# Order of the Pool engine's end-of-group work: the shift of y through y_new, y_mid and y_old, and the rebuild of xT

A Trainium2 kernel in raw Bass, reviewed for correctness before it was run.

## The reference

~~~python
import numpy as np
import jax
import jax.numpy as jnp
def _softmax(x, axis=-1):
    return jax.nn.softmax(x, axis=axis)
def _gelu(x):
    return jax.nn.gelu(x, approximate=True)
def _silu(x):
    return jax.nn.silu(x)
def _sigmoid(x):
    return jax.nn.sigmoid(x)
def _layernorm(x, axis=-1, eps=1e-05):
    m = jnp.mean(x, axis=axis, keepdims=True)
    v = jnp.var(x, axis=axis, keepdims=True)
    return (x - m) / jnp.sqrt(v + eps)
def _scatter_add(tgt, idx, src, axis=0):
    return tgt.at[idx].add(src)
def _segment_sum(src, seg, n):
    return jax.ops.segment_sum(src, seg, n)
kernel_name = 'mk_cond_resid_d2_seqx_r2_a05498'
def setup_inputs(seed: int=0):
    np.random.seed(seed)
    _w = jnp.asarray
    def _rec_inputs():
        import jax
        import jax.numpy as jnp
        _rk = jax.random.key(seed)
        x = -0.000125 + 0.9999 * jax.random.normal(jax.random.fold_in(_rk, 1), (32, 128, 512), jnp.float32)
        _lenS = 128 - jax.random.randint(jax.random.fold_in(_rk, 7), (32,), 0, max(1, 128 // 4) + 1, jnp.int32)
        _lenS2 = 128 - jax.random.randint(jax.random.fold_in(_rk, 8), (32,), 0, max(1, 128 // 4) + 1, jnp.int32)
        cond_1024 = -0.00493535 + 1.00056 * jax.random.normal(jax.random.fold_in(_rk, 11), (32, 512), jnp.float32)
        return (x, cond_1024)
    x, cond_1024 = _rec_inputs()
    def _L0_cond_setup():
        import jax, jax.numpy as jnp
        import numpy as np
        N, T, D, H = (64, 256, 512, 512)
        key = jax.random.key(seed)
        k1, k2, k3, k4 = jax.random.split(key, 4)
        x = jax.random.normal(k1, (N, T, D), dtype=jnp.float32)
        h0 = jax.random.normal(k2, (N, H), dtype=jnp.float32)
        Wx = jax.random.normal(k3, (D, H), dtype=jnp.float32) / np.sqrt(D)
        Wh = jax.random.normal(k4, (H, H), dtype=jnp.float32) / np.sqrt(H)
        b = jnp.zeros((H,), dtype=jnp.float32)
        return {'x': x, 'h0': h0, 'Wx': Wx, 'Wh': Wh, 'b': b}
    _L0_cond_all = _L0_cond_setup()
    _L0_cond_in = {k: v for k, v in _L0_cond_all.items() if k in ('Wx', 'Wh', 'b')}
    del _L0_cond_all
    def _L1_cond_setup():
        import jax, jax.numpy as jnp
        import numpy as np
        import math
        N, T, D, H = (64, 256, 512, 512)
        key = jax.random.key(seed)
        k1, k2, k3, k4 = jax.random.split(key, 4)
        x = jax.random.normal(k1, (N, T, D), dtype=jnp.float32)
        h0 = jax.random.normal(k2, (N, H), dtype=jnp.float32)
        Wx = jax.random.normal(k3, (D, 4 * H), dtype=jnp.float32) / math.sqrt(D)
        Wh = jax.random.normal(k4, (H, 4 * H), dtype=jnp.float32) / math.sqrt(H)
        b = jnp.zeros((4 * H,), dtype=jnp.float32)
        return {'x': x, 'h0': h0, 'Wx': Wx, 'Wh': Wh, 'b': b}
    _L1_cond_all = _L1_cond_setup()
    _L1_cond_in = {k: v for k, v in _L1_cond_all.items() if k in ('Wx', 'Wh', 'b')}
    del _L1_cond_all
    return {'x': x, 'cond_1024': cond_1024, 'L0_cond_Wx': _L0_cond_in['Wx'], 'L0_cond_Wh': _L0_cond_in['Wh'], 'L0_cond_b': _L0_cond_in['b'], 'L1_cond_Wx': _L1_cond_in['Wx'], 'L1_cond_Wh': _L1_cond_in['Wh'], 'L1_cond_b': _L1_cond_in['b']}
def reference(x, cond_1024, L0_cond_Wx, L0_cond_Wh, L0_cond_b, L1_cond_Wx, L1_cond_Wh, L1_cond_b):
    import jax
    import jax.numpy as jnp
    def _L0_cond_ref(x, h0, Wx, Wh, b):
        import jax, jax.numpy as jnp
        import numpy as np
        N, T, D, H = (64, 256, 512, 512)
        xW = jnp.einsum('ntd,dh->nth', x, Wx) + b
        xW_t = jnp.swapaxes(xW, 0, 1)
        def step(prev_h, xw):
            next_h = jnp.tanh(prev_h @ Wh + xw)
            return (next_h, next_h)
        _, h_t = jax.lax.scan(step, h0, xW_t)
        return jnp.swapaxes(h_t, 0, 1)
    def _L1_cond_ref(x, h0, Wx, Wh, b):
        import jax, jax.numpy as jnp
        import numpy as np
        import math
        N, T, D, H = (64, 256, 512, 512)
        Hdim = h0.shape[1]
        xW = jnp.einsum('ntd,dg->ntg', x, Wx) + b
        def step(carry, xw_t):
            prev_h, prev_c = carry
            a = xw_t + prev_h @ Wh
            i = jax.nn.sigmoid(a[:, :Hdim])
            f = jax.nn.sigmoid(a[:, Hdim:2 * Hdim])
            o = jax.nn.sigmoid(a[:, 2 * Hdim:3 * Hdim])
            g = jnp.tanh(a[:, 3 * Hdim:])
            next_c = f * prev_c + i * g
            next_h = o * jnp.tanh(next_c)
            return ((next_h, next_c), next_h)
        c0 = jnp.zeros_like(h0)
        _, hs = jax.lax.scan(step, (h0, c0), jnp.swapaxes(xW, 0, 1))
        return jnp.swapaxes(hs, 0, 1)
    x = x + _L0_cond_ref(x, cond_1024, L0_cond_Wx, L0_cond_Wh, L0_cond_b)
    x = x + _L1_cond_ref(x, cond_1024, L1_cond_Wx, L1_cond_Wh, L1_cond_b)
    return x
_drawn_inputs = setup_inputs
def setup_inputs(seed=0):
    import zlib
    import numpy as np
    out = dict(_drawn_inputs(seed))
    spreads = {'L0_cond_b': (0.0, 0.1), 'L1_cond_b': (0.0, 0.295)}
    factors = {}
    for name, (base, spread) in spreads.items():
        noise = np.random.default_rng([zlib.crc32(name.encode()), seed]).standard_normal(out[name].shape)
        drawn = base * np.exp(spread * noise) if base else spread * noise
        out[name] = jnp.asarray(drawn.astype(out[name].dtype))
    for name, factor in factors.items():
        out[name] = (out[name] * factor).astype(out[name].dtype)
    return out
~~~

## The kernel before

This version failed with a data race:

~~~text
RaceCondition: Single-core race (core 0)
WRITE(y_old) without proper synchronization with prior op READ(y_old) which is Pool instruction #39, but this WRITE is only synchronized with Pool instructions through #38.
Prior Instruction I-617 :  PL TensorTensor wait:S[lstm_h]>=4 out=[dt.float32@result_set+384:[[512, 128], [1, 128]]] in=[dt.float32@y_old_set+384:[[512, 128], [1, 128]], dt.float32@h_l_set:[[128, 128], [1, 128]]] op=AluOpType.add  update:S[out_step]++1
Current Instruction I-623 :  PL TensorCopy wait:S[y_new_to_mid]>=2 out=[dt.float32@y_old_set:[[512, 128], [1, 512]]] in=[dt.float32@y_mid_set:[[512, 128], [1, 512]]]  update:S[y_mid_to_old]++1
~~~

~~~python
from contextlib import ExitStack
import concourse.bass as bass
from concourse import mybir
ALU = mybir.AluOpType
ACT = mybir.ActivationFunctionType
F32 = mybir.dt.float32
F32R = mybir.dt.float32r
P = 128
TG = 4
STAGES = 5
DMA = 16
def rnn_lstm_kernel(nc, x, h0, WxR, WhR, bR, WxL, WhL, bL, out):
    B, T, D = x.shape
    H = WhR.shape[0]
    J = H // P
    G = WhL.shape[1] // H
    GU = G * P
    NG = T // TG
    assert D == H and B * J == P and TG * B == P and J == TG and GU == 512
    ctx = ExitStack()
    with ctx:
        def sb(name, shape, dt=F32):
            return ctx.enter_context(nc.sbuf_tensor(name, shape, dt))
        def bank(name):
            return ctx.enter_context(nc.psum_tensor(name, [P, 512], F32))
        def sem(name):
            return ctx.enter_context(nc.semaphore(name))
        wxl_hi = sb("wxl_hi", [P, J, G * H], F32R)
        wxl_lo = sb("wxl_lo", [P, J, G * H], F32R)
        whl = sb("whl", [P, J, G * H])
        wxr_hi = sb("wxr_hi", [P, J, H], F32R)
        wxr_lo = sb("wxr_lo", [P, J, H], F32R)
        whr = sb("whr", [P, J, H])
        bias_l = sb("bias_l", [P, J, G, P])
        bias_r = sb("bias_r", [P, H])
        ident = sb("ident", [P, P])
        x_rows = sb("x_rows", [P, D])
        xT_hi = sb("xT_hi", [P, J, P], F32R)
        xT_lo = sb("xT_lo", [P, J, P], F32R)
        xT = sb("xT", [P, J, TG, B])
        yT = sb("yT", [P, J, TG, B])
        yT_hi = sb("yT_hi", [P, J, P], F32R)
        yT_lo = sb("yT_lo", [P, J, P], F32R)
        xr_rows = sb("xr_rows", [P, H])
        xr_sliced = sb("xr_sliced", [P, TG, P])
        xl_rows = sb("xl_rows", [P, J, GU])
        xl_sliced = sb("xl_sliced", [P, TG, GU])
        x_sliced = sb("x_sliced", [P, TG, P])
        y_new = sb("y_new", [P, TG, P])
        y_mid = sb("y_mid", [P, TG, P])
        y_old = sb("y_old", [P, TG, P])
        result = sb("result", [P, TG, P])
        h0_sliced = sb("h0_sliced", [P, P])
        pre_r = sb("pre_r", [P, P])
        h_r = sb("h_r", [P, P])
        hT_r = sb("hT_r", [P, J, B])
        pre_l = sb("pre_l", [P, GU])
        gates = sb("gates", [P, GU])
        fc = sb("fc", [P, P])
        ig = sb("ig", [P, P])
        c = sb("c", [P, P])
        tanh_c = sb("tanh_c", [P, P])
        h_l = sb("h_l", [P, P])
        hT_l = sb("hT_l", [P, J, B])
        stage = [xl_rows, xl_sliced]
        ps_l = bank("ps_l")
        ps_r = bank("ps_r")
        ps_tr = bank("ps_tr")
        ps_tl = bank("ps_tl")
        ps_xt = bank("ps_xt")
        ps_xr = bank("ps_xr")
        ps_xl = [bank("ps_xl0"), bank("ps_xl1")]
        s_h0 = sem("h0_loaded")
        s_wxr = sem("wxr_loaded")
        s_whr = sem("whr_loaded")
        s_wxl = [sem("wxl_loaded0"), sem("wxl_loaded1")]
        s_whl = sem("whl_loaded")
        s_bias_r = sem("bias_r_loaded")
        s_bias_l = sem("bias_l_loaded")
        s_ident0 = sem("ident_zeroed")
        s_ident = sem("ident_ready")
        s_c0 = sem("c_zeroed")
        w_hi = sem("weights_high")
        w_split = sem("weights_split")
        x_rows_in = sem("x_rows_in")
        x_sliced_in = sem("x_sliced_in")
        x_T = sem("x_transposed")
        xT_high = sem("xT_high")
        xT_split = sem("xT_split")
        xT_whole = sem("xT_whole")
        xr_mm = sem("xr_product")
        xr_out = sem("xr_evacuated")
        xr_moved = sem("xr_moved")
        rnn_mm = sem("rnn_product")
        rnn_pre = sem("rnn_preactivation")
        rnn_h = sem("rnn_h")
        rnn_T = sem("rnn_h_transposed")
        rnn_hT = sem("rnn_hT")
        y_done = sem("y_step")
        yT_done = sem("yT_step")
        yT_high = sem("yT_high")
        yT_split = sem("yT_split")
        y_mid_ready = sem("y_new_to_mid")
        y_shift = sem("y_mid_to_old")
        xl_mm = sem("xl_product")
        xl_out = sem("xl_evacuated")
        xl_moved = sem("xl_moved")
        lstm_mm = sem("lstm_product")
        lstm_pre = sem("lstm_preactivation")
        lstm_act = sem("lstm_activation")
        lstm_fc = sem("lstm_products_of_c")
        lstm_c = sem("lstm_c")
        lstm_h = sem("lstm_h")
        lstm_T = sem("lstm_h_transposed")
        lstm_hT = sem("lstm_hT")
        out_done = sem("out_step")
        stored = sem("out_stored")
        FIRST_FULL, LAST_FULL = STAGES, NG - 2
        def schedule(eng, step):
            for n in range(FIRST_FULL):
                step(n, n)
            with eng.Fori(FIRST_FULL, LAST_FULL + 1) as n:
                step(n, FIRST_FULL)
            for n in range(LAST_FULL + 1, NG + STAGES - 1):
                step(n, n)
        def works(at, stage_of):
            return 0 <= at - stage_of < NG
        def wait(eng, s, value):
            if not (isinstance(value, int) and value <= 0):
                eng.wait_ge(s, value)
        def sliced_dram(t, first):
            v = t.rearrange("b t (j u) -> j b t u", j=J)
            return [v[j, :, bass.ds(first, TG), :] for j in range(J)]
        block = ctx.enter_context(nc.Block())
        @block.sync
        def _(sp):
            def load_x_rows(group):
                for t in range(TG):
                    src = x.rearrange("b t d -> t b d")[bass.ds(group * TG + t, 1), :, :]
                    sp.dma_start(x_rows[t * B:(t + 1) * B, :], src.rearrange("t b d -> (t b) d")).then_inc(x_rows_in, DMA)
            def load_x_sliced(group):
                for j, src in enumerate(sliced_dram(x, group * TG)):
                    sp.dma_start(x_sliced[j * B:(j + 1) * B, :, :], src).then_inc(x_sliced_in, DMA)
            def load_wxl(k):
                sp.dma_start(stage[(k + 1) % 2][:, :, :].rearrange("p a n -> p (a n)"),
                             WxL[k * P:(k + 1) * P, :]).then_inc(s_wxl[k % 2], DMA)
            def store(group):
                sp.wait_ge(out_done, TG * (group + 1))
                for j, dst in enumerate(sliced_dram(out, group * TG)):
                    sp.dma_start(dst, result[j * B:(j + 1) * B, :, :]).then_inc(stored, DMA)
            load_x_rows(0)
            for j in range(J):
                sp.dma_start(h0_sliced[j * B:(j + 1) * B, :], h0[:, j * P:(j + 1) * P]).then_inc(s_h0, DMA)
            sp.dma_start(stage[0][:, :, :], WxR.rearrange("(k p) n -> p k n", p=P)).then_inc(s_wxr, DMA)
            sp.dma_start(whr[:, :, :], WhR.rearrange("(k p) n -> p k n", p=P)).then_inc(s_whr, DMA)
            sp.dma_start(bias_r[:, :], bass.AP(tensor=bR.tensor, offset=0, ap=[[0, P], [1, H]])).then_inc(s_bias_r, DMA)
            for j in range(J):
                sp.dma_start(bias_l[:, j, :, :], bass.AP(tensor=bL.tensor, offset=j * P, ap=[[0, P], [H, G], [1, P]])
                             ).then_inc(s_bias_l, DMA)
            load_wxl(0)
            sp.wait_ge(w_split, 1)
            load_wxl(1)
            sp.dma_start(whl[:, :, :], WhL.rearrange("(k p) n -> p k n", p=P)).then_inc(s_whl, DMA)
            def body(n, at):
                if at == 2:
                    for k in (2, 3):
                        sp.wait_ge(w_split, k)
                        load_wxl(k)
                if works(at, 1):
                    wait(sp, y_done, (n - 1) * TG)
                    load_x_sliced(n - 1)
                if works(at, 3):
                    for j in range(J):
                        if j == 0 and works(at, 4):
                            sp.wait_ge(lstm_pre, 2 * TG * (n - 3))
                        if j == J - 1 and works(at, 4):
                            store(n - 4)
                        sp.wait_ge(xl_out, J * (n - 3) + j + 1)
                        for t in range(TG):
                            sp.dma_start(xl_sliced[j * B:(j + 1) * B, t, :], xl_rows[t * B:(t + 1) * B, j, :]
                                         ).then_inc(xl_moved, DMA)
                elif works(at, 4):
                    store(n - 4)
                if works(at + 1, 0):
                    sp.wait_ge(x_T, J * (n + 1))
                    load_x_rows(n + 1)
                if works(at, 1):
                    if works(at, 2):
                        sp.wait_ge(rnn_pre, TG * (n - 1))
                    sp.wait_ge(xr_out, n)
                    for t in range(TG):
                        for j in range(J):
                            sp.dma_start(xr_sliced[j * B:(j + 1) * B, t, :],
                                         xr_rows[t * B:(t + 1) * B, j * P:(j + 1) * P]).then_inc(xr_moved, DMA)
            schedule(sp, body)
            sp.wait_ge(stored, DMA * J * NG)
        def per_step(step):
            def body(n, at):
                for t in range(TG):
                    step(n, at, t)
            return body
        @block.gpsimd
        def _(pool):
            nc.gpsimd.memset(ident[:, :], 0.0).then_inc(s_ident0, 1)
            pool.wait_ge(s_ident0, 1)
            nc.gpsimd.affine_select(out=ident[:, :], in_=ident[:, :], compare_op=ALU.not_equal, fill=1.0, base=0,
                                    pattern=[[-1, P]], channel_multiplier=1).then_inc(s_ident, 1)
            def step(n, at, t):
                if works(at, 4):
                    s = (n - 4) * TG + t
                    if t == 0:
                        wait(pool, stored, DMA * J * (n - 4))
                        pool.wait_ge(y_shift, n - 3)
                    pool.wait_ge(lstm_h, s + 1)
                    nc.gpsimd.tensor_tensor(result[:, t, :], y_old[:, t, :], h_l[:, :], ALU.add).then_inc(out_done, 1)
                if works(at, 2):
                    s = (n - 2) * TG + t
                    if t == 0:
                        pool.wait_ge(x_sliced_in, DMA * J * (n - 1))
                        wait(pool, y_mid_ready, n - 2)
                    pool.wait_ge(rnn_h, s + 1)
                    nc.gpsimd.tensor_tensor(y_new[:, t, :], x_sliced[:, t, :], h_r[:, :], ALU.add).then_inc(y_done, 1)
                    if t == 0:
                        pool.wait_ge(xT_whole, n - 1)
                        wait(pool, yT_split, n - 2)
                    pool.wait_ge(rnn_hT, s + 2)
                    nc.gpsimd.tensor_tensor(yT[:, :, t, :], xT[:, :, t, :], hT_r[:, :, :], ALU.add).then_inc(yT_done, 1)
                if t == TG - 1:
                    if works(at, 3):
                        wait(pool, y_mid_ready, n - 3 + 1)
                        nc.gpsimd.tensor_copy(y_old[:, :, :], y_mid[:, :, :]).then_inc(y_shift, 1)
                    if works(at, 2):
                        pool.wait_ge(y_done, (n - 1) * TG)
                        if works(at, 3):
                            pool.wait_ge(y_shift, n - 2)
                        nc.gpsimd.tensor_copy(y_mid[:, :, :], y_new[:, :, :]).then_inc(y_mid_ready, 1)
                    if works(at, 1):
                        pool.wait_ge(xT_split, n)
                        if works(at, 2):
                            pool.wait_ge(yT_done, (n - 1) * TG)
                        nc.gpsimd.tensor_tensor(xT[:, :, :, :].rearrange("p k t b -> p (k t b)"),
                                                xT_hi[:, :, :].bitcast(F32).rearrange("p k m -> p (k m)"),
                                                xT_lo[:, :, :].bitcast(F32).rearrange("p k m -> p (k m)"),
                                                ALU.add).then_inc(xT_whole, 1)
            schedule(pool, per_step(step))
        @block.scalar
        def _(act):
            def split_high(loaded, value, src, dst):
                act.wait_ge(loaded, value)
                nc.scalar.activation(dst, src, ACT.Copy).then_inc(w_hi, 1)
            split_high(s_wxr, DMA, stage[0][:, :, :], wxr_hi[:, :, :])
            act.wait_ge(rnn_T, 1)
            nc.scalar.activation(hT_r[:, :, :].rearrange("p k b -> p (k b)"), ps_tr[:, 0:P], ACT.Copy).then_inc(rnn_hT, 1)
            def step(n, at, t):
                if works(at, 4):
                    s = (n - 4) * TG + t
                    act.wait_ge(lstm_pre, 2 * s + 1)
                    nc.scalar.activation(gates[:, 0:2 * P], pre_l[:, 0:2 * P], ACT.Sigmoid).then_inc(lstm_act, 1)
                    act.wait_ge(lstm_pre, 2 * s + 2)
                    nc.scalar.activation(gates[:, 3 * P:GU], pre_l[:, 3 * P:GU], ACT.Tanh).then_inc(lstm_act, 1)
                    nc.scalar.activation(gates[:, 2 * P:3 * P], pre_l[:, 2 * P:3 * P], ACT.Sigmoid).then_inc(lstm_act, 1)
                    act.wait_ge(lstm_c, s + 1)
                    nc.scalar.activation(tanh_c[:, :], c[:, :], ACT.Tanh).then_inc(lstm_act, 1)
                if works(at, 2):
                    s = (n - 2) * TG + t
                    act.wait_ge(rnn_pre, s + 1)
                    wait(act, y_done, s)
                    nc.scalar.activation(h_r[:, :], pre_r[:, :], ACT.Tanh).then_inc(rnn_h, 1)
                    act.wait_ge(rnn_T, s + 2)
                    wait(act, yT_done, s)
                    nc.scalar.activation(hT_r[:, :, :].rearrange("p k b -> p (k b)"), ps_tr[:, 0:P],
                                         ACT.Copy).then_inc(rnn_hT, 1)
                if at == 2:
                    split_high(s_wxl[t % 2], DMA * (t // 2 + 1), stage[(t + 1) % 2][:, :, :].rearrange("p a n -> p (a n)"),
                               wxl_hi[:, t, :])
                if t == TG - 1:
                    if works(at, 2):
                        act.wait_ge(yT_done, (n - 1) * TG)
                        if works(at, 3):
                            act.wait_ge(xl_mm, (n - 2) * J)
                        nc.scalar.activation(yT_hi[:, :, :].rearrange("p k m -> p (k m)"),
                                             yT[:, :, :, :].rearrange("p k t b -> p (k t b)"), ACT.Copy).then_inc(yT_high, 1)
                    if works(at, 0):
                        act.wait_ge(x_T, (n + 1) * J)
                        if works(at, 1):
                            act.wait_ge(xr_mm, n)
                            act.wait_ge(xT_whole, n)
                        nc.scalar.activation(xT_hi[:, :, :].rearrange("p k m -> p (k m)"), ps_xt[:, :],
                                             ACT.Copy).then_inc(xT_high, 1)
            schedule(act, per_step(step))
        @block.vector
        def _(dve):
            nc.vector.memset(c[:, :], 0.0).then_inc(s_c0, 1)
            def split_low(src, high, dst):
                return nc.vector.tensor_tensor(dst, src, high.bitcast(F32), ALU.subtract)
            dve.wait_ge(w_hi, 1)
            split_low(stage[0][:, :, :], wxr_hi[:, :, :], wxr_lo[:, :, :]).then_inc(w_split, 1)
            dve.wait_ge(rnn_hT, 1)
            nc.vector.tensor_copy(hT_l[:, :, :], hT_r[:, :, :]).then_inc(lstm_hT, 1)
            dve.wait_ge(s_bias_r, DMA)
            dve.wait_ge(s_bias_l, DMA * J)
            def step(n, at, t):
                if works(at, 4):
                    s = (n - 4) * TG + t
                    if at == 4 and t == 0:
                        dve.wait_ge(s_c0, 1)
                    if t == 0:
                        dve.wait_ge(xl_moved, DMA * J * TG * (n - 3))
                    dve.wait_ge(lstm_mm, s + 1)
                    for half in (0, 1):
                        cols = slice(half * 2 * P, (half + 1) * 2 * P)
                        nc.vector.tensor_tensor(pre_l[:, cols], ps_l[:, cols], xl_sliced[:, t, cols],
                                                ALU.add).then_inc(lstm_pre, 1)
                    dve.wait_ge(lstm_act, 4 * s + 1)
                    nc.vector.tensor_tensor(fc[:, :], gates[:, P:2 * P], c[:, :], ALU.mult).then_inc(lstm_fc, 1)
                    dve.wait_ge(lstm_act, 4 * s + 2)
                    nc.vector.tensor_tensor(ig[:, :], gates[:, 0:P], gates[:, 3 * P:GU], ALU.mult).then_inc(lstm_fc, 1)
                    dve.wait_ge(lstm_fc, 2 * s + 2)
                    nc.vector.tensor_tensor(c[:, :], fc[:, :], ig[:, :], ALU.add).then_inc(lstm_c, 1)
                if works(at, 2):
                    s = (n - 2) * TG + t
                    if t == 0:
                        dve.wait_ge(xr_moved, DMA * J * TG * (n - 1))
                    dve.wait_ge(rnn_mm, s + 1)
                    nc.vector.tensor_tensor(pre_r[:, :], ps_r[:, 0:P], xr_sliced[:, t, :], ALU.add).then_inc(rnn_pre, 1)
                if works(at, 4):
                    s = (n - 4) * TG + t
                    dve.wait_ge(lstm_act, 4 * s + 4)
                    wait(dve, out_done, s)
                    nc.vector.tensor_tensor(h_l[:, :], gates[:, 2 * P:3 * P], tanh_c[:, :], ALU.mult).then_inc(lstm_h, 1)
                    dve.wait_ge(lstm_T, s + 1)
                    nc.vector.tensor_copy(hT_l[:, :, :].rearrange("p k b -> p (k b)"), ps_tl[:, 0:P]).then_inc(lstm_hT, 1)
                if works(at, 3):
                    dve.wait_ge(xl_mm, (n - 3) * J + t + 1)
                    nc.vector.tensor_tensor(xl_rows[:, t, :], ps_xl[t % 2][:, :],
                                            bias_l[:, t, :, :].rearrange("p g u -> p (g u)"), ALU.add).then_inc(xl_out, 1)
                if at == 2:
                    dve.wait_ge(w_hi, t + 2)
                    split_low(stage[(t + 1) % 2][:, :, :].rearrange("p a n -> p (a n)"), wxl_hi[:, t, :],
                              wxl_lo[:, t, :]).then_inc(w_split, 1)
                if t == TG - 1:
                    if works(at, 1):
                        dve.wait_ge(xr_mm, n)
                        nc.vector.tensor_tensor(xr_rows[:, :], ps_xr[:, :], bias_r[:, :], ALU.add).then_inc(xr_out, 1)
                    if works(at, 2):
                        dve.wait_ge(yT_high, n - 1)
                        split_low(yT[:, :, :, :].rearrange("p k t b -> p (k t b)"),
                                  yT_hi[:, :, :].rearrange("p k m -> p (k m)"),
                                  yT_lo[:, :, :].rearrange("p k m -> p (k m)")).then_inc(yT_split, 1)
                    if works(at, 0):
                        dve.wait_ge(xT_high, n + 1)
                        split_low(ps_xt[:, :], xT_hi[:, :, :].rearrange("p k m -> p (k m)"),
                                  xT_lo[:, :, :].rearrange("p k m -> p (k m)")).then_inc(xT_split, 1)
            schedule(dve, per_step(step))
        @block.tensor
        def _(pe):
            def recurrent(ps, hT, w, cols):
                for k in range(J):
                    for j in range(J):
                        last = nc.tensor.matmul(ps[j * B:(j + 1) * B, 0:cols], hT[:, k, :], w(k, j),
                                                start=(k == 0), stop=(k == J - 1))
                return last
            def whr_slice(k, j):
                return whr[:, k, j * P:(j + 1) * P]
            def whl_slice(k, j):
                return whl[:, k, :].rearrange("p (g j u) -> p j g u", j=J, u=P)[:, j, :, :]
            def wxl_slice(w, k, j):
                return w[:, k, :].rearrange("p (g j u) -> p j g u", j=J, u=P)[:, j, :, :]
            def input_product(ps, hi, lo, w_high, w_low, k):
                nc.tensor.matmul(ps[:, :], hi, w_high, start=(k == 0), stop=False)
                nc.tensor.matmul(ps[:, :], lo, w_high, start=False, stop=False)
                return nc.tensor.matmul(ps[:, :], hi, w_low, start=False, stop=(k == J - 1))
            pe.wait_ge(s_ident, 1)
            pe.wait_ge(s_h0, DMA * J)
            nc.tensor.transpose(ps_tr[:, 0:P], h0_sliced[:, :], ident[:, :]).then_inc(rnn_T, 1)
            def step(n, at, t):
                if works(at, 4):
                    s = (n - 4) * TG + t
                    if at == 4 and t == 0:
                        pe.wait_ge(s_whl, DMA)
                    pe.wait_ge(lstm_hT, s + 1)
                    recurrent(ps_l, hT_l, whl_slice, GU).then_inc(lstm_mm, 1)
                if works(at, 2):
                    s = (n - 2) * TG + t
                    if at == 2 and t == 0:
                        pe.wait_ge(s_whr, DMA)
                    pe.wait_ge(rnn_hT, s + 1)
                    recurrent(ps_r, hT_r, whr_slice, P).then_inc(rnn_mm, 1)
                if works(at, 3):
                    if at == 3 and t == 0:
                        pe.wait_ge(w_split, 1 + J)
                    if t == 0:
                        pe.wait_ge(yT_split, n - 2)
                    if at > 3 or t >= 2:
                        pe.wait_ge(xl_out, (n - 3) * J + t - 1)
                    for k in (0, 1):
                        input_product(ps_xl[t % 2], yT_hi[:, k, :], yT_lo[:, k, :],
                                      wxl_slice(wxl_hi, k, t), wxl_slice(wxl_lo, k, t), k)
                if works(at, 2):
                    pe.wait_ge(rnn_h, s + 1)
                    nc.tensor.transpose(ps_tr[:, 0:P], h_r[:, :], ident[:, :]).then_inc(rnn_T, 1)
                if works(at, 3):
                    for k in (2, 3):
                        last = input_product(ps_xl[t % 2], yT_hi[:, k, :], yT_lo[:, k, :],
                                             wxl_slice(wxl_hi, k, t), wxl_slice(wxl_lo, k, t), k)
                    last.then_inc(xl_mm, 1)
                if works(at, 4):
                    pe.wait_ge(lstm_h, (n - 4) * TG + t + 1)
                    nc.tensor.transpose(ps_tl[:, 0:P], h_l[:, :], ident[:, :]).then_inc(lstm_T, 1)
                if works(at, 1):
                    if at == 1 and t == 0:
                        pe.wait_ge(w_split, 1)
                    if t == 0:
                        pe.wait_ge(xT_split, n)
                        wait(pe, xr_out, n - 1)
                    last = input_product(ps_xr, xT_hi[:, t, :], xT_lo[:, t, :], wxr_hi[:, t, :], wxr_lo[:, t, :], t)
                    if t == TG - 1:
                        last.then_inc(xr_mm, 1)
                if works(at, 0):
                    if t == 0:
                        pe.wait_ge(x_rows_in, DMA * TG * (n + 1))
                        wait(pe, xT_split, n)
                    nc.tensor.transpose(ps_xt[:, t * P:(t + 1) * P], x_rows[:, t * P:(t + 1) * P], ident[:, :]
                                        ).then_inc(x_T, 1)
            schedule(pe, per_step(step))
_INS = ["x", "cond_1024", "L0_cond_Wx", "L0_cond_Wh", "L0_cond_b", "L1_cond_Wx", "L1_cond_Wh", "L1_cond_b"]
def kernel(**inputs):
    import numpy as np
    import concourse.bacc as bacc
    from concourse.bass_utils import run_bass_kernel_spmd
    nc = bacc.Bacc("TRN2", target_bir_lowering=False, num_devices=1)
    arrays, args = {}, []
    for name in _INS:
        a = np.ascontiguousarray(inputs[name])
        arrays[f"in_{name}"] = a
        args.append(nc.dram_tensor(f"in_{name}", a.shape, mybir.dt.from_np(a.dtype), kind="ExternalInput").ap())
    shape = inputs["x"].shape
    out = nc.dram_tensor("out_0", shape, F32, kind="ExternalOutput").ap()
    rnn_lstm_kernel(nc, *args, out)
    r = run_bass_kernel_spmd(nc, [arrays], core_ids=[0])
    return r.results[0]["out_0"]
~~~

## The change

The kernel pipelines a tanh RNN and an LSTM over groups of four time steps, and the RNN output y passes through three buffers until the LSTM's residual add two stages later needs it. At the last step of each group the Pool engine now takes all its waits first, rebuilds xT, and then shifts y_mid into y_old and y_new into y_mid. Putting the copies last lets the waits on `y_done` and `yT_done` also cover the residual add that still reads y_old. It also takes the copies out of the path of the xT sum that the next group needs.

~~~diff
--- before.py
+++ after.py
@@ -226,23 +226,23 @@
                     pool.wait_ge(rnn_hT, s + 2)
                     nc.gpsimd.tensor_tensor(yT[:, :, t, :], xT[:, :, t, :], hT_r[:, :, :], ALU.add).then_inc(yT_done, 1)
                 if t == TG - 1:
                     if works(at, 3):
-                        wait(pool, y_mid_ready, n - 3 + 1)
-                        nc.gpsimd.tensor_copy(y_old[:, :, :], y_mid[:, :, :]).then_inc(y_shift, 1)
+                        wait(pool, y_mid_ready, n - 2)
                     if works(at, 2):
                         pool.wait_ge(y_done, (n - 1) * TG)
-                        if works(at, 3):
-                            pool.wait_ge(y_shift, n - 2)
-                        nc.gpsimd.tensor_copy(y_mid[:, :, :], y_new[:, :, :]).then_inc(y_mid_ready, 1)
                     if works(at, 1):
                         pool.wait_ge(xT_split, n)
                         if works(at, 2):
                             pool.wait_ge(yT_done, (n - 1) * TG)
                         nc.gpsimd.tensor_tensor(xT[:, :, :, :].rearrange("p k t b -> p (k t b)"),
                                                 xT_hi[:, :, :].bitcast(F32).rearrange("p k m -> p (k m)"),
                                                 xT_lo[:, :, :].bitcast(F32).rearrange("p k m -> p (k m)"),
                                                 ALU.add).then_inc(xT_whole, 1)
+                    if works(at, 3):
+                        nc.gpsimd.tensor_copy(y_old[:, :, :], y_mid[:, :, :]).then_inc(y_shift, 1)
+                    if works(at, 2):
+                        nc.gpsimd.tensor_copy(y_mid[:, :, :], y_new[:, :, :]).then_inc(y_mid_ready, 1)
             schedule(pool, per_step(step))
         @block.scalar
         def _(act):
             def split_high(loaded, value, src, dst):
~~~

## The check

The check is the build for the chip, then a run in the instruction-level simulator with its race detector on. The run must end, and the outputs must be finite and agree with the reference within bounds. The ways it can end:

A. it passes
B. a data race: two accesses to the same memory (SBUF, PSUM or DRAM) that nothing orders, a PSUM bank conflict among them
C. a semaphore race: a wait that different increments can meet, or an increment or clear that is not ordered with a wait and can change what the wait sees
D. deadlock or hang: instructions wait on each other for ever, whether the build finds the cycle, the simulator stops, or the run times out
E. NaN or inf turns up in an output or on the way
F. wrong values: finite, but they differ from the reference by more than the check allows
G. a read of memory that was never written or still holds another tile's data, or an access out of bounds
H. the build refuses the kernel: no space, an operand or instruction that the hardware rules do not allow, or a check of the builder such as low-precision accumulation
I. the chip stops the program with an error

## The review, before the run

The failed run sets the standard for ordering. Its detector does not accept Pool program order: it reported a Pool TensorCopy against an earlier Pool TensorTensor, "only synchronized with Pool instructions through #38". Knowledge is a prefix of an engine's instructions, and in this kernel it is gained through semaphore waits. The Trainium skill's GPSIMD reference likewise says that consecutive Pool instructions are no barrier between the Q7 cores.

**y_old, read by `result`, written by the shift (steady state).** At n=4, t=3 the Pool order is the result add, the y_new add, the yT add, the waits, xT, then the y_old copy. `pool.wait_ge(y_done, (n - 1) * TG)` waits for 12, which is this step's y_new add. `yT_done` at 12 is this step's yT add. Both come after the result add, so the prefix covers it and the reported pair is closed here.

**y_mid, read by the y_old copy, written by the y_mid copy.** This place deserves the least trust. The old code had `pool.wait_ge(y_shift, n - 2)` between the two copies; the new code has nothing:
`nc.gpsimd.tensor_copy(y_old[:, :, :], y_mid[:, :, :]).then_inc(y_shift, 1)`
`nc.gpsimd.tensor_copy(y_mid[:, :, :], y_new[:, :, :]).then_inc(y_mid_ready, 1)`
- Both first run in one trip at n=3, t=3. The latest Pool instruction known complete by then is the yT add, through `yT_done` >= 8.
- After it come the xT sum and the y_old copy, neither of them waited for. The second copy overwrites all 512 columns of y_mid that the first one reads.
- This is the same kind of pair as the reported one, a Pool write after a Pool read, with even less distance. The next wait on `y_shift` is in the following group.

**y_old in the drain.** At n = NG+2 = 34, stages 3 and 4 work, but stages 2 and 1 do not.
- The `y_done` and `yT_done` waits are therefore skipped. Only `wait(pool, y_mid_ready, n - 2)` remains, for 32, which was reached at n=33.
- The result add at t=3 reads y_old, and the y_old copy follows it at once.
- `lstm_h` for that step proves only the result add of t=2, through the DVE's `wait(dve, out_done, s)`. The originally reported pair is open again here.

**Checked and found safe**
- y_mid written, then read by the y_old copy: `y_mid_ready` >= n-2 counts every earlier y_mid copy, since the first is at n=2.
- y_old written, then read by `result`: `y_shift` >= n-3 at t=0, first 1 at n=4, and the increment came at n=3.
- y_new written, then copied: the `y_done` wait covers all four adds. Next overwrite: `y_mid_ready` >= n-2 at the next group's t=0.
- xT overwritten: `yT_done` covers the four Pool readers, and `xT_split` covers both inputs.
- xT_hi and xT_lo reused: ACT waits on `xr_mm` and `xT_whole`, and the DVE's low half follows `xT_high`.
- Deadlock: no added wait depends on a later Pool instruction. The copies need only earlier increments, and `xT_whole` comes no later than before.
- Semaphore counts: each semaphore touched still gets one increment per group from the same engine, so no wait becomes ambiguous.
- Shapes, dtypes, space and bounds: operands are unchanged, and the earlier version built and ran into n=4.
- Numerics: the high/low split products are untouched, and in program order the values shift correctly.

The only way to a pass would be for the detector to forgive same-engine reads followed by writes, and the earlier report shows that it does not. The n=3 pair should be met first.

Chances: A 3%, B 94%, C 0.5%, D 0.5%, E 0.3%, F 0.8%, G 0.3%, H 0.4%, I 0.2%.

Forecast: B

## The result

The version failed with a data race.

~~~text
RaceCondition: Single-core race (core 0)
WRITE(y_mid) without proper synchronization with prior op READ(y_mid) which is Pool instruction #28, but this WRITE is only synchronized with Pool instructions through #26.
Prior Instruction I-590 :  PL TensorCopy out=[dt.float32@y_old_set:[[512, 128], [1, 512]]] in=[dt.float32@y_mid_set:[[512, 128], [1, 512]]]  update:S[y_mid_to_old]++1
Current Instruction I-591 :  PL TensorCopy out=[dt.float32@y_mid_set:[[512, 128], [1, 512]]] in=[dt.float32@y_new_set:[[512, 128], [1, 512]]]  update:S[y_new_to_mid]++1
~~~

## The repair

A later version passed the same check. Against the failing version:

~~~diff
--- before.py
+++ after.py
@@ -148,6 +148,9 @@
                 sp.wait_ge(out_done, TG * (group + 1))
                 for j, dst in enumerate(sliced_dram(out, group * TG)):
                     sp.dma_start(dst, result[j * B:(j + 1) * B, :, :]).then_inc(stored, DMA)
+            def shift_old(n):
+                sp.wait_ge(y_mid_ready, DMA * (n - 2))
+                sp.dma_start(y_old[:, :, :], y_mid[:, :, :]).then_inc(y_shift, DMA)
             load_x_rows(0)
             for j in range(J):
                 sp.dma_start(h0_sliced[j * B:(j + 1) * B, :], h0[:, j * P:(j + 1) * P]).then_inc(s_h0, DMA)
@@ -173,14 +176,21 @@
                     for j in range(J):
                         if j == 0 and works(at, 4):
                             sp.wait_ge(lstm_pre, 2 * TG * (n - 3))
-                        if j == J - 1 and works(at, 4):
-                            store(n - 4)
+                        if j == J - 1:
+                            if works(at, 4):
+                                store(n - 4)
+                            shift_old(n)
                         sp.wait_ge(xl_out, J * (n - 3) + j + 1)
                         for t in range(TG):
                             sp.dma_start(xl_sliced[j * B:(j + 1) * B, t, :], xl_rows[t * B:(t + 1) * B, j, :]
                                          ).then_inc(xl_moved, DMA)
                 elif works(at, 4):
                     store(n - 4)
+                if works(at, 2):
+                    if works(at, 3):
+                        sp.wait_ge(y_shift, DMA * (n - 2))
+                    sp.wait_ge(y_done, TG * (n - 1))
+                    sp.dma_start(y_mid[:, :, :], y_new[:, :, :]).then_inc(y_mid_ready, DMA)
                 if works(at + 1, 0):
                     sp.wait_ge(x_T, J * (n + 1))
                     load_x_rows(n + 1)
@@ -210,14 +220,14 @@
                     s = (n - 4) * TG + t
                     if t == 0:
                         wait(pool, stored, DMA * J * (n - 4))
-                        pool.wait_ge(y_shift, n - 3)
+                        pool.wait_ge(y_shift, DMA * (n - 3))
                     pool.wait_ge(lstm_h, s + 1)
                     nc.gpsimd.tensor_tensor(result[:, t, :], y_old[:, t, :], h_l[:, :], ALU.add).then_inc(out_done, 1)
                 if works(at, 2):
                     s = (n - 2) * TG + t
                     if t == 0:
                         pool.wait_ge(x_sliced_in, DMA * J * (n - 1))
-                        wait(pool, y_mid_ready, n - 2)
+                        wait(pool, y_mid_ready, DMA * (n - 2))
                     pool.wait_ge(rnn_h, s + 1)
                     nc.gpsimd.tensor_tensor(y_new[:, t, :], x_sliced[:, t, :], h_r[:, :], ALU.add).then_inc(y_done, 1)
                     if t == 0:
@@ -226,10 +236,6 @@
                     pool.wait_ge(rnn_hT, s + 2)
                     nc.gpsimd.tensor_tensor(yT[:, :, t, :], xT[:, :, t, :], hT_r[:, :, :], ALU.add).then_inc(yT_done, 1)
                 if t == TG - 1:
-                    if works(at, 3):
-                        wait(pool, y_mid_ready, n - 2)
-                    if works(at, 2):
-                        pool.wait_ge(y_done, (n - 1) * TG)
                     if works(at, 1):
                         pool.wait_ge(xT_split, n)
                         if works(at, 2):
@@ -238,10 +244,6 @@
                                                 xT_hi[:, :, :].bitcast(F32).rearrange("p k m -> p (k m)"),
                                                 xT_lo[:, :, :].bitcast(F32).rearrange("p k m -> p (k m)"),
                                                 ALU.add).then_inc(xT_whole, 1)
-                    if works(at, 3):
-                        nc.gpsimd.tensor_copy(y_old[:, :, :], y_mid[:, :, :]).then_inc(y_shift, 1)
-                    if works(at, 2):
-                        nc.gpsimd.tensor_copy(y_mid[:, :, :], y_new[:, :, :]).then_inc(y_mid_ready, 1)
             schedule(pool, per_step(step))
         @block.scalar
         def _(act):
~~~

## Which parts matter

Each of these was run through the same check:

- only the part of the repair at lines 184 to 184 (from `if works(at + 1, 0):`) of the failing version: failed with a data race ("RaceCondition: Single-core race (core 0) / WRITE(y_mid) without proper synchronization with prior op WRITE(y_mid) which is Pool instruction #18, but this WRITE is only synchronized with Pool instructions through #15. The current op is SDMA packets on HWDGE queue of SP (qSPDynamicHW) engines 0,1,2,3,4,5,6,7,8,9,10,11,12,13,14,15 (#52 on engine 0). / Prior Instruction I-588 :  PL TensorCopy out=[dt.float32@y_mid_set:[[512, 128], [1, 512]]] in=[dt.float32@y_new_set:[[512, 128], [1, 512]]]  update:S[y_new_to_mid]++1")
- only the part of the repair at lines 220 to 220 (from `wait(pool, y_mid_ready, n - 2)`) of the failing version: deadlocked ("DeadlockException: Deadlock detected! / simulate(): machine quiescent with 51 timeline(s) still parked — deadlock: /   core 0 I-135: parked on SemWait { wait: SyncWait { sync_type: semaphore, id: 127, ant_name: Some("y_step"), wait_mode: sem_ge_imm, wait_value: Some(8), wait_reg: None }, receive_overhead_ns: 0 }")
- only the part of the repair at lines 229 to 244 (from `if works(at, 3):`) of the failing version: deadlocked ("DeadlockException: Deadlock detected! / simulate(): machine quiescent with 51 timeline(s) still parked — deadlock: /   core 0 I-1343: parked on SemWait { wait: SyncWait { sync_type: semaphore, id: 133, ant_name: Some("xl_product"), wait_mode: sem_ge_imm, wait_value: Some(2), wait_reg: None }, receive_overhead_ns: 7 }")
- the repair without its part at lines 176 to 177 (from `if j == J - 1 and works(at, 4):`) of the failing version: deadlocked ("DeadlockException: Deadlock detected! / simulate(): machine quiescent with 21 timeline(s) still parked — deadlock: /   core 0 I-1398: parked on SemWait { wait: SyncWait { sync_type: semaphore, id: 121, ant_name: Some("xr_moved"), wait_mode: sem_ge_imm, wait_value: Some(768), wait_reg: None }, receive_overhead_ns: 11 }")
- the repair without its part at lines 184 to 184 (from `if works(at + 1, 0):`) of the failing version: deadlocked ("DeadlockException: Deadlock detected! / simulate(): machine quiescent with 51 timeline(s) still parked — deadlock: /   core 0 I-135: parked on SemWait { wait: SyncWait { sync_type: semaphore, id: 127, ant_name: Some("y_step"), wait_mode: sem_ge_imm, wait_value: Some(8), wait_reg: None }, receive_overhead_ns: 0 }")
- the repair without its part at lines 213 to 213 (from `pool.wait_ge(y_shift, n - 3)`) of the failing version: failed with a semaphore race ("SemaphoreRace: Pool (I-625) waits for semaphore $132 y_mid_to_old >= 1, which can be met part-way through SP (I-157) (incremented it to 16): on hardware the wait may pass before all of it has landed.")

## Why

**The fault.** Two consecutive Pool copies at the end of a group have no wait between them:

`nc.gpsimd.tensor_copy(y_old[:, :, :], y_mid[:, :, :]).then_inc(y_shift, 1)`
`nc.gpsimd.tensor_copy(y_mid[:, :, :], y_new[:, :, :]).then_inc(y_mid_ready, 1)`

The first reads all of y_mid and the second overwrites it. The change removed `pool.wait_ge(y_shift, n - 2)`, which stood between them. The detector does not take Pool program order as ordering.

**The numbers.**
- Pool's instructions in code order, from one and without waits, are memset 1, affine_select 2 and the xT sum of n=1 at 3.
- Trip n=2 gives eight adds at 4–11, the xT sum at 12 and the y_mid copy at 13.
- Trip n=3 gives eight adds at 14–21, the xT sum at 22, the y_old copy at 23 and the y_mid copy at 24.
- The tool's numbers run five higher. The same offset turns the result add of n=4, t=3 in the earlier version (34 by count) into the reported #39.
- So #26 is the last yT add of n=3, covered by `pool.wait_ge(yT_done, (n - 1) * TG)` at 8. #27 is the xT sum. #28 is the y_old copy that reads y_mid, and nothing waits for it.

**Was the removed wait enough for this pair?** The earlier version had it and ran both copies at n=3 without complaint. It failed only in the following group, on y_old. Restoring the wait in the failing version is not run.

**What cures it.** The repair moves both copies to DMAs on SP. In the repair `sp.wait_ge(y_shift, DMA * (n - 2))` stands between the DMA that reads y_mid and the one that overwrites it. It is a completion wait, so it orders the two accesses and does not merely silence the check.

In a full trip `shift_old(n)` also follows `store(n - 4)`, whose wait on `out_done` covers every result add that read the old y_old. That holds in the drain as well.

**The other lines.** They are the consequences of the move, and the runs of parts show how they interlock.
- SP's y_mid DMA alone leaves Pool's copy in place. The wait on `y_done` reaches #15, while Pool's y_mid write is #18.
- Scaling only the `y_mid_ready` wait makes Pool, at n=3, t=0, want 16 where one increment of 1 has come. That wait precedes Pool's next y_new add, so SP, at the start of its trip n=3, never sees `y_done` reach 8.
- Dropping SP's y_mid DMA from the repair starves the same Pool wait, with the same SP wait reported.
- Removing only the Pool copies also starves it. ACT then lacks `y_done` for h_r at n=3, t=1. PE waits on `rnn_h` before its last products of that step, and DVE waits for `xl_product` at 2.
- Without `shift_old`, SP stops at `y_shift` in trip n=3, ahead of that trip's xr_sliced loads. DVE, at n=4, t=0, then waits for `xr_moved` at 768.
- Leaving `y_shift` at n - 3 lets the wait be met part-way through a DMA's 16 increments, which is the semaphore race.

By reading, removing Pool's early waits on `y_mid_ready` and `y_done` is clean-up, since Pool no longer copies; no run of the repair keeps them.

**Not settled.** No run isolates the new `y_shift` wait inside the repair, nor shows that the copies had to leave Pool. The failing version's y_old pair in the drain (n=34), where the `y_done` and `yT_done` waits are skipped, is a reading of the code and not run. The offset of five has no shown cause.

## On a chip

Harm on a chip is not shown, and the checker may be the stricter of the two here. The Trainium skill's GPSIMD Engine Reference says that each core serves its own 16 partitions and starts the next instruction after finishing its share, and its stale-read warning concerns partitions another core wrote; both copies here stay within the same partitions. No chip run settles it.

## The review in hindsight

The review was right, on the pair and on the trip. The deciding step was to treat knowledge of Pool as a prefix gained, in this kernel, through semaphores, taken from the earlier report's "only synchronized with Pool instructions through #38". It then named the last proven instruction: "The latest Pool instruction known complete by then is the yT add, through `yT_done` >= 8." That is the #26 of the message, with the xT sum and the y_old copy unproven after it.

It also asked whether the wait that closes the reported y_old pair covers the next pair, and saw that the deleted `pool.wait_ge(y_shift, n - 2)` had stood between the two copies that read and overwrite y_mid, with nothing in its place.

One flaw: it cited the skill's remark that consecutive Pool instructions are no barrier between cores in support. That warning concerns partitions written by a different core, and both copies here are partition-aligned, so it supports the detector's verdict less than the earlier report does. The drain race it named remains not run.

## What to carry to other kernels

When a change moves same-engine instructions or deletes a wait on the engine's own semaphore, list every read-then-overwrite, write-then-read and write-then-write pair that the wait or the old order served, not only the one in the last error message. For each pair, find the newest instruction whose completion some wait proves. This detector did not accept program order on Pool, even for adjacent copies. When such copies move to DMA, take the increments and the waits on their semaphores from 1 to 16 per transfer together: here a wait scaled without its DMA deadlocked, and a wait left unscaled was reported as a semaphore race.
